# A change to a kernel

A Trainium2 kernel in raw Bass. Each change is traced through the code before it is run; then its result is given, and at the end why.

## The inputs

The reference program's inputs, by name, type and shape:

~~~text
x: float32 [32, 64, 128]
ctx_1024: float32 [32, 1601, 128]
mask_BxS2_bk0: bool [32, 1601]
L0_xattn_ln_x_g: float32 [128]
L0_xattn_ln_x_b: float32 [128]
L0_xattn_ln_l_g: float32 [128]
L0_xattn_ln_l_b: float32 [128]
L0_xattn_Wq: float32 [128, 1024]
L0_xattn_Wkv: float32 [128, 2048]
L0_xattn_Wout: float32 [1024, 128]
L0_xattn_ln_o_g: float32 [128]
L0_xattn_ln_o_b: float32 [128]
L0_attn_Wq: float32 [128, 128]
L0_attn_bq: float32 [128]
L0_attn_Wk: float32 [128, 128]
L0_attn_bk: float32 [128]
L0_attn_Wv: float32 [128, 128]
L0_attn_bv: float32 [128]
L0_attn_Wo: float32 [128, 128]
L0_attn_bo: float32 [128]
L0_attn_slopes: float32 [16]
L0_ffn_clip_x: float32 [1]
L0_ffn_clip_down: float32 [1]
L0_ffn_w_gate: float32 [352, 128]
L0_ffn_w_up: float32 [352, 128]
L0_ffn_w_down: float32 [128, 352]
~~~

## The kernel

This version passes the check below. Parts that the changes do not touch are left out, as marked.

~~~python
import collections
from contextlib import ExitStack
import numpy as np
import concourse.bass as bass
from concourse import mybir
F32 = mybir.dt.float32
F16 = mybir.dt.float16
BF16 = mybir.dt.bfloat16
U8 = mybir.dt.uint8
I32 = mybir.dt.int32
I8 = mybir.dt.int8
ALU = mybir.AluOpType
ACT = mybir.ActivationFunctionType
AX = mybir.AxisListType
B, M, N, D, H, E = 32, 64, 1601, 128, 16, 64
HQ = H * M
PAIRS = B // 2
P = 128
HALF = HQ // 2
LAG = 2
# ... lines 21 to 26 left out
FPAD = 384
# ... lines 28 to 41 left out
class Plan:
    def __init__(self, first, split, at):
        self.own = False
# ... lines 45 to 55 left out
        self.STEPS = len(self.steps)
# ... lines 57 to 62 left out
        odd, inner = self.of_batch(1, at["ODD"]), self.of_queries(at["NEXT"]) + self.of_batch(0, at["EVEN"])
# ... lines 64 to 105 left out
WHOLE = Plan(0, ({0}, {0}), dict(
    STATS={14: (0, 5), 15: (5, 9), 16: (9, 13)}, AGGR=17, RSTD=18, XHAT=20, MASK=21,
    START=dict(QP=[-3, -3], QC=[-2, -2], QL=[-1, -1], T=[0.5, 1.5, 2.5, 3.5], MAX=[11 + m // 3 + 0.5 * (m % 3 > 0) for m in range(32)], MT=23),
    ODD=dict(T=[0.5, 1.5, 2.5, 3.5], MAX=[11 + m // 3 + 0.5 * (m % 3 > 0) for m in range(32)], MT=23),
    NEXT=dict(QP=[5.5, 6.5], QC=[24.5, 26.5], QL=[33.5, 35.5]),
    EVEN=dict(T=[28.5, 29.5, 30.5, 31.5], MAX=[39 + m // 3 + 0.5 * (m % 3 > 0) for m in range(32)], MT=51), XV={8: (0, 3), 9: (3, 6), 10: (6, 9), 11: (9, 11), 12: (11, 13)},
    RDEN=(8, 8),
    MOVE=28, ST1=[10, 11, 14, 15], YN=[13, 17], XB=18, ST2=19, M0=21, P0=21, X1=22, X1B=23, M1=22, P1=23, XH=24, XHT=25, XHT_OUT=26, QKV=27, QKV_OUT=28,
    VBLK=29, KEXP=30, SC=34, ALIBI=[35, 37], SMAX=37, SHIFT=38, EXP=40, PT=[41, 43], PT_OUT=[42, 44],
    PV=45, CX=47, CXT=48, CXT_OUT=49, WO=50, X2=51, P2=51))
WINDOW = Plan(N - 400, ({0, 1, 2, 3, 4}, {0, 1, 2, 3, 4}), dict(
    STATS={4: (0, 4)}, AGGR=4, RSTD=5, XHAT=6, MASK=7,
    START=dict(QP=[-3, -3], QC=[-2, -2], QL=[-1, -1], T=[-2.5], MAX=[1, 1, 2, 2, 3, 3, 4, 4], MT=4.25),
    ODD=dict(T=[0], MAX=[2.5, 3, 3, 3.5, 4, 4, 4.5, 5], MT=6), AHEAD=[15.5],
    NEXT=dict(QP=[0, 0.5], QC=[1.5, 6.5], QL=[8.5, 9.5]),
    EVEN=dict(T=[7.5], MAX=[10.5, 11, 11, 11.5, 12, 12, 12.5, 13], MT=14.25), XV={2: (0, 4)},
    RDEN=(3, 7), MOVE=11, ST1=[3, 4, 5, 6], YN=[7, 7], XB=8, ST2=8, M0=9, P0=9, X1=10, X1B=20, M1=10, P1=11,
    XH=12, XHT=13, XHT_OUT=13, QKV=14, QKV_OUT=14, VBLK=15, KEXP=15.5, SC=17, ALIBI=[18, 20], SMAX=21, SHIFT=23, EXP=24,
    PT=[24, 25], PT_OUT=[24, 25], PV=26, CX=27, CXT=28, CXT_OUT=28, WO=29, X2=30, P2=31.5))
class Drain:
    def __init__(self, own, at):
# ... lines 127 to 138 stand in the diff
    es = ExitStack()
    with es:
        sb = lambda name, shape, dt: es.enter_context(nc.sbuf_tensor(name, shape, dt))
        def happened(value):
# ... lines 143 to 158 left out
        s_last_den = es.enter_context(nc.semaphore("last_den"))
        s_last_rden = es.enter_context(nc.semaphore("last_rden"))
# ... lines 161 to 189 left out
        s_ffn_done = es.enter_context(nc.semaphore("ffn_done"))
# ... lines 191 to 206 left out
        s_latents_moved = es.enter_context(nc.semaphore("latents_moved"))
        s_xb_ready = es.enter_context(nc.semaphore("xb_ready"))
        s_x1b_ready = es.enter_context(nc.semaphore("x1b_ready"))
# ... lines 210 to 217 left out
        s_amaxes = es.enter_context(nc.semaphore("amaxes"))
        s_x2_centred = es.enter_context(nc.semaphore("x2_centred"))
        s_x2_stored = es.enter_context(nc.semaphore("x2_stored"))
# ... lines 221 to 246 left out
        s_xf_ready = es.enter_context(nc.semaphore("xf_ready"))
        s_tsc_shifted = es.enter_context(nc.semaphore("tsc_shifted"))
        s_uc_copied = es.enter_context(nc.semaphore("uc_copied"))
        s_ul_copied = es.enter_context(nc.semaphore("ul_copied"))
        s_st1_done = es.enter_context(nc.semaphore("st1_done"))
# ... lines 252 to 256 left out
        s_x2_ready = es.enter_context(nc.semaphore("x2_ready"))
# ... lines 258 to 311 left out
        wvF = sb("wvF", [P, 2, HQ], F32)
        wout_sb = sb("wout_sb", [P, 8, D], F32)
        arena = sb("arena", [P, 14336], F32)
        x2_all = sb("x2_all", [P, PAIRS, D], F32)
        xf_all = sb("xf_all", [P, PAIRS, D], F32)
        amax = sb("amax", [P, PAIRS], F32)
# ... lines 318 to 337 left out
        z_c = words(0, 2, HQ)
        z_l = words(2048, 2, HQ)
        u_first = words(4096, HQ)
        rdenb = words(5120, 8, 2 * M)
        y_n = words(6144, 8, 2 * M)
# ... lines 343 to 395 left out
        fwT = sb("fwT", [P, 2, FPAD], BF16)
# ... lines 397 to 406 left out
        x2 = sb("x2", [P, D], F32)
# ... lines 408 to 418 left out
        sel = sb("sel", [P, E], F32)
# ... lines 420 to 422 left out
        bank = [es.enter_context(nc.psum_tensor(f"bank{k}", [P, 512], F32)) for k in range(8)]
        ubank, sbank, jbank, abank = bank[0:2], bank[2:4], bank[4:6], bank[6:8]
# ... lines 425 to 434 left out
        LATE_JOBS = sorted(((kind, k) for kind in ("wv", "lt", "aw") for k, at in enumerate(LATE[kind]) if at is not None),
                           key=lambda j: LATE[j[0]][j[1]])
        LATE_BY_ACT = ("wv", "aw")
# ... lines 438 to 441 left out
        def late_done(kind, k):
            by_act = kind in LATE_BY_ACT
            count = sum((j in LATE_BY_ACT) == by_act for j, _ in LATE_JOBS[:late_made(kind, k)])
# ... lines 445 to 451 left out
        def heads_of(t, half, odd):
            at = HALF * odd + 256 * half
            return t[:, :, at:at + 256]
# ... lines 455 to 459 left out
        def background(plan, i, since, s, tail):
            for back in range(2):
                if since > back:
                    tail(plan, i - 1 - back, s + back * 2 * plan.STEPS)
        def drain_pairs(plan, tail, first, end):
            for s in range(first, end):
                if plan is WINDOW:
                    tail(BEFORE_LAST, PAIRS - 2, s)
                tail(LAST_PAIR, PAIRS - 1, s)
        def tail_banks(plan):
            return jbank if plan.own else abank
# ... lines 471 to 477 stand in the diff
        def on_dve(m):
            return m + 1 - on_pool(m)
        block = es.enter_context(nc.Block())
        @block.sync
        def _(sp):
# ... lines 483 to 506 left out
            def den_rows(b, par, pair):
                sp.wait_ge(s_ul_copied, 2 * b + 2)
                sp.wait_ge(s_uc_copied, 2 * b + 2)
                if happened(b):
                    sp.wait_ge(s_rden_ready, b)
                sp.dma_start(dcol[:, 0, :], z_c[127:128, par, :]).then_inc(s_den_col, 16)
                if par == 0:
                    sp.wait_ge(s_latents_moved, pair + 1)
                sp.dma_start(dcol[:, 1, :], z_l[127:128, par, :]).then_inc(s_den_col, 16)
# ... lines 516 to 520 left out
            def rden_spread(b, par):
                sp.wait_ge(s_den_stored, 16 * b + 16)
                row = den_dram[par, :].rearrange("(h c q) -> h c q", h=2, q=M)
                for odd in range(2):
                    sp.dma_start(rdenb[E * odd:E * odd + E, :, M * par:M * par + M], row[odd].partition_broadcast(E)).then_inc(s_den_loaded, 16)
# ... lines 526 to 544 left out
            def load_ffn():
                sp.wait_ge(s_qk_moved[1], 32 * PAIRS - 32)
# ... lines 547 to 550 left out
            def attention(plan):
# ... lines 552 to 554 left out
                sp.dma_start(lat[:, 4:PAIRS, :], x_pairs[:, 4:PAIRS, :]).then_inc(s_in_lat_rest, 16)
# ... lines 556 to 560 left out
                sp.dma_start(wout_sb[:, :, :], wout.rearrange("(c p) n -> p c n", p=P)).then_inc(s_in_wout, 16)
# ... lines 562 to 636 left out
        def _(pool):
# ... lines 638 to 722 left out
            def tail(plan, p, s):
# ... lines 724 to 735 left out
                if s == at["X1B"]:
                    pool.wait_ge(s_x1_ready, p + 1)
                    if happened(p):
                        pool.wait_ge(s_x2_ready, p)
# ... lines 740 to 745 left out
                if s == at["P2"]:
# ... lines 747 to 752 left out
                    if not plan.own:
                        pool.wait_ge(s_x2_centred, p + 1)
                        pool.wait_ge(s_rstd_b, p + 1)
                        g.tensor_tensor(xf_all[:, bass.ds(p, 1), :].rearrange("p o d -> p (o d)"), x2c[:, :], srs[:, 2:3].to_broadcast([P, D]), ALU.mult).then_inc(s_xf_ready, 1)
                        g.tensor_copy(x2_all[:, bass.ds(p, 1), :].rearrange("p o d -> p (o d)"), x2[:, :]).then_inc(s_x2_stored, 1)
            def attention(plan):
# ... lines 759 to 773 left out
                def body(i, since, last):
                    for s in range(2 * plan.STEPS):
# ... lines 776 to 784 left out
                        background(plan, i, since, s, tail)
# ... lines 786 to 789 left out
                    if since:
                        tail(plan, i - 1, 2 * plan.STEPS - 0.5)
                    if last:
                        low_probs(plan, i, 1, plan.STEPS - 1)
                    if since > 1:
                        tail(plan, i - 2, 4 * plan.STEPS - 0.5)
                body(0, 0, False)
                body(1, 1, False)
# ... lines 798 to 804 stand in the diff
            with pool.If(pool.value_load(early_flag[0:1, 0:1], min_val=0, max_val=1) == 0):
# ... lines 806 to 812 stand in the diff
            for j in range(4):
                pool.wait_ge(s_h8_ready, j + 1)
                part = slice(512 * j, 512 * j + 512)
                g.tensor_copy(hq[:, 2, part], h8[:, 2, part]).then_inc(s_hq_ready, 1)
            for j in range(2):
                pool.wait_ge(s_y_scaled, j + 1)
                pool.wait_ge(s_x2_stored, PAIRS - 1)
                g.tensor_tensor(yout[:, j, :], yout[:, j, :], x2_all[:, 4 * j:4 * j + 4, :].rearrange("p a d -> p (a d)"), ALU.add).then_inc(s_y_pool, 1)
        @block.scalar
        def _(act):
            a = nc.scalar
            act.dma_start(mask8[:, :], mask).then_inc(s_in_mask, 16)
            for n, w in enumerate((lnl_g, lnl_b, lnx_g, lnx_b)):
# ... lines 826 to 847 left out
            def setup(plan):
                for kind, k in SETUP:
# ... lines 850 to 852 left out
                    if kind == "mask":
                        view = lambda r, c0, c1: bk[0:r, c0 * B:c1 * B].rearrange("p (c b) -> p b c", b=B)
                        tail = P if plan.PAIRED else plan.TAIL
# ... lines 856 to 860 left out
                    if kind == "wq":
                        a.activation(wq_h[:, HALF * k:HALF * k + HALF], bk[:, :], ACT.Copy, scale=Q_IN).then_inc(s_wq_hi, 1)
# ... lines 863 to 866 left out
            def late_weights(s):
# ... lines 868 to 873 left out
                for kind, k in late_at(s):
# ... lines 875 to 877 left out
                    if kind == "wv":
                        a.activation(wvF[:, k // 2, HALF * (k % 2):HALF * (k % 2) + HALF], bk[:, :], ACT.Copy).then_inc(s_late_act, 1)
# ... lines 880 to 883 left out
            def prep(plan, i, last, t):
                n = 0 if i is None else i + 1
                for job in plan.jobs(i, last):
# ... lines 887 to 896 left out
                    if job.kind == "QC":
# ... lines 898 to 900 left out
                        for odd in range(2):
                            dst = heads_of(qkc_h if i is None else qkn_h, job.index, odd)
                            a.activation(dst, by_batch(both[odd]), ACT.Identity, bias=ident[:, 127:128]).then_inc(s_qk_hi, 1)
                    if job.kind == "QL":
                        for odd in range(2):
                            a.activation(heads_of(qkl_h, job.index, odd), by_batch(both[odd]), ACT.Copy).then_inc(s_qk_hi, 1)
            def probs(plan, i, k, t, part):
# ... lines 908 to 910 left out
                if part == 1:
                    if (k, t) in plan.SPLIT:
# ... lines 913 to 915 left out
                        a.activation(p_all[0:r, (plan.halves_made(0, k, t) - 1) % 2, :], sbank[t % SRING][0:r, :], ACT.Exp, bias=bias).then_inc(s_probs_ready, 1)
# ... lines 917 to 924 left out
                else:
                    a.activation(p32[0:r, slot, :], sbank[t % SRING][0:r, :], ACT.Exp, bias=bias).then_inc(s_probs_ready, 1)
            def copy_context_part(plan, b, pair, k, h):
# ... lines 928 to 930 left out
                a.activation(z_c[:, k, HALF * h:HALF * h + HALF], ubank[h][:, :], ACT.Copy).then_inc(s_uc_copied, 1)
            def copy_latents_part(plan, b, pair, k, h):
                act.wait_ge(s_values_done, b * plan.STEPS + min(h + 1, plan.LAT))
                if k == 0 and happened(pair):
                    act.wait_ge(s_latents_moved, pair)
                dst = u_first if k == 0 else z_l[:, 1, :]
                a.activation(dst[:, HALF * h:HALF * h + HALF], ubank[h][:, :], ACT.Copy).then_inc(s_ul_copied, 1)
            def move_latents(p):
                act.wait_ge(s_ul_copied, 4 * p + 2)
                if happened(2 * p):
                    act.wait_ge(s_yn_done, 2 * p)
                a.activation(z_l[:, 0, :], u_first, ACT.Copy).then_inc(s_latents_moved, 1)
# ... lines 943 to 947 left out
            def drained(plan, p, s):
                self_exp(plan, p, s)
                tail(plan, p, s)
            def tail(plan, p, s):
# ... lines 952 to 982 left out
            def attention(plan):
# ... lines 984 to 1016 left out
                drain_pairs(plan, drained, 0, 12)
# ... lines 1018 to 1022 left out
            drain_pairs(None, drained, 12, DRAIN_STEPS)
# ... lines 1024 to 1031 left out
            for m in range(12):
# ... lines 1033 to 1040 left out
                else:
                    if on_dve(m) > 2:
                        act.wait_ge(s_h_ready, on_dve(m) - 2)
                    a.activation(sil[:, on_dve(m) % 2, :], bank[2 + m % 3][:, :], ACT.Silu, scale=sgu[:, 0, c:c + 1]).then_inc(s_silu_ready, 1)
            for j in range(4):
                act.wait_ge(s_h8_ready, j + 1)
                part = slice(512 * j, 512 * j + 512)
                a.activation(hq[:, 0:2, part], h8[:, 0:2, part], ACT.Copy).then_inc(s_hq_act, 1)
        @block.tensor
        def _(pe):
            mm = nc.tensor.matmul
# ... lines 1052 to 1058 left out
            for k in range(2):
                mm(setup_bank("wq", k)[:, :], fold_map[:, 3, :], wq_sb[:, HALF * k:HALF * k + HALF], start=True, stop=True).then_inc(s_setup_made, 1)
# ... lines 1061 to 1101 left out
            def ffn_weights(plan, t):
                for n, kind, k in ffn_at(t):
                    bk = jbank[n % 2]
                    if n < 2:
                        pe.wait_ge(s_jobs_taken, plan.base(PAIRS - 1) + sum(j.banks for j in plan.LAST))
                    else:
                        pe.wait_ge(s_ffn_done, n - 1)
# ... lines 1109 to 1124 left out
            def make(plan, i, last, job):
# ... lines 1126 to 1139 left out
                if job.kind == "QP":
# ... lines 1141 to 1146 left out
                    for c in range(4 * job.index, 4 * job.index + 4):
                        to, heads = bk[:, (c % 4) * P:(c % 4) * P + P], slice(c * P, c * P + P)
# ... lines 1149 to 1151 left out
                if job.kind in ("QC", "QL"):
                    cl = ("QC", "QL").index(job.kind)
                    if i is None:
                        pe.wait_ge(s_setup_dve, setup_done("wk", 2 * cl + 1))
                        pe.wait_ge(s_mask_made, 1)
                    pe.wait_ge(s_jobs_taken, plan.through(i, last, "QP", None, job.index))
                    for c in range(4 * job.index, 4 * job.index + 4):
                        to = slice((c % 4) * M, (c % 4) * M + M)
# ... lines 1160 to 1163 left out
                if job.kind == "MAX":
                    hq_tile, part = divmod(job.index, plan.PARTS)
# ... lines 1166 to 1172 left out
                    col = slice(hq_tile * P, hq_tile * P + P)
# ... lines 1174 to 1214 left out
            def values(plan, i, k, t):
# ... lines 1216 to 1226 left out
                if tile == 0 and happened(2 * b - 1 + max(halves)):
                    pe.wait_ge(s_uc_copied, 2 * b - 1 + max(halves))
                if tile == 1:
                    pe.wait_ge(s_ul_copied, 2 * b + max(halves) + 1)
# ... lines 1231 to 1244 left out
            def before_self_scores(plan, p, s):
                if s == plan.at["SC"]:
# ... lines 1247 to 1249 left out
                    if not plan.own:
                        pe.wait_ge(s_vblk_ready, p + 1)
                        if happened(p):
                            pe.wait_ge(s_x2_ready, p)
            def transposed_group(m):
                to = (*ubank, *abank)[m]
                if m < 2:
                    pe.wait_ge(s_uc_copied, 2 * B)
                    pe.wait_ge(s_ul_copied, 2 * B)
                if m >= 2:
                    pe.wait_ge(s_x2_ready, PAIRS - 1)
                for c in range(4):
                    pair = 4 * m + c
# ... lines 1263 to 1279 stand in the diff
                        pe.wait_ge(s_latents_moved, p + 1)
                        if not happened(p):
                            pe.wait_ge(*late_done("lt", 2))
                        if happened(p) and not plan.own:
                            pe.wait_ge(s_self_scores, 2 * p - 1)
                    if q == 2 and happened(p) and not plan.own:
                        pe.wait_ge(s_self_scores, 2 * p)
                        if at["X2"] < 2 * plan.STEPS:
                            pe.wait_ge(s_x2_ready, p)
                    for c in (2 * q, 2 * q + 1):
                        for cl, z in enumerate((z_c, z_l)):
                            for odd in range(2):
                                head, col = (2 * c + odd) * E, HALF * odd + c * M
                                op = mm((one, two)[q // 2][E * odd:E * odd + E, (c % 4) * P:(c % 4) * P + P], wvF[:, cl, head:head + E],
                                        z[:, :, col:col + M], start=cl == 0, stop=cl == 1)
                    if q in (1, 3):
                        op.then_inc(s_st1_done, 1)
                if plan.own:
                    for m in (m for m in range(3) if XFT_AT[m] == s):
                        transposed_group(m)
# ... lines 1300 to 1306 stand in the diff
                    pe.wait_ge(s_yn_done, 2 * p + 2)
                    pe.wait_ge(s_in_wout, 16)
                    for c in range(8):
                        op = mm(one[:, 0:D], y_n[:, c, :], wout_sb[:, c, :], start=c == 0, stop=c == 7)
                    op.then_inc(s_attn_a, 1)
                if s == at["XHT"]:
                    pe.wait_ge(s_xh_ready, p + 1)
                    nc.tensor.transpose(one[:, 0:P], xh[:, :], ident[:, :]).then_inc(s_attn_a, 1)
                if s == at["QKV"]:
                    pe.wait_ge(s_xhT_ready, p + 1)
                    mm(one[:, 0:P], awT[:, 0, :], xhT[:, :], start=True, stop=True)
                    op = mm(two[:, 0:P] if plan.own else one[:, P:2 * P], awT[:, 1, :], xhT[:, :], start=True, stop=True)
                    if plan.own:
                        op.then_inc(s_last_key, 1)
                    for k in range(2):
                        for half in range(2):
                            op = mm((sbank[0] if plan.own else one)[64 * half:64 * half + 64, (2 + k) * P:(3 + k) * P], xhT[:, k * M:k * M + M], awT[:, 2, :], start=True, stop=True)
                    op.then_inc(s_attn_a, 1)
                if s == at["SC"]:
                    for hf in range(2):
                        rws = slice(64 * hf, 64 * hf + 64)
                        for k in range(2):
                            op = mm(scores_banks(plan)[hf][64 * k:64 * k + 64, :], qT[rws, k * M:k * M + M], kexp[rws, k, :, :], start=True, stop=True)
                        op.then_inc(s_attn_b, 1)
                for m in (m for m in range(2) if s in at["PT"] and at["PT"][m] == s):
# ... lines 1332 to 1338 stand in the diff
                        op = nc.tensor.transpose(probs_bank(plan, m)[:, c * P:c * P + P], tsc[:, 2 * hp:2 * hp + 2, :].rearrange("p h k -> p (h k)"), ident[:, :])
                    op.then_inc(s_attn_b, 1)
                for g in (g for g in range(2) if plan.own and at["PV"][g] == s):
                    pe.wait_ge(s_pT_ready, 2 * p + g + 1)
                    pe.wait_ge(s_vblk_ready, p + 1)
                    for hp in range(4 * g, 4 * g + 4):
                        for k in range(2):
                            op = mm(two[64 * k:64 * k + 64, 18 * hp:18 * hp + 18], pT[:, hp, k * M:k * M + M], vblk[:, k, hp, :], start=True, stop=True)
                    if g == 1:
                        op.then_inc(s_attn_b, 1)
                if s == at["PV"]:
                    pe.wait_ge(s_pT_ready, 2 * p + 2)
                    pe.wait_ge(s_vblk_ready, p + 1)
                    for k in range(2):
                        for hp in range(8):
                            op = mm(two[64 * k:64 * k + 64, 18 * hp:18 * hp + 18], pT[:, hp, k * M:k * M + M], vblk[:, k, hp, :], start=True, stop=True)
                    op.then_inc(s_attn_b, 1)
                if s == at["CXT"]:
                    pe.wait_ge(s_cx_ready, p + 1)
                    nc.tensor.transpose(two[:, 0:P], cx[:, :], ident[:, :]).then_inc(s_attn_b, 1)
# ... lines 1359 to 1367 stand in the diff
                    prep(plan, None, False, t)
                    prep(plan, None, False, t + 0.25)
                    prep(plan, None, False, t + 0.5)
                def body(i, since, last):
                    for s in range(2 * plan.STEPS):
# ... lines 1373 to 1377 left out
                        if t >= LAG:
                            values(plan, i, k, t - LAG)
                        elif since or k == 1:
                            values(plan, i - 1 + k, 1 - k, t - LAG + plan.STEPS)
                        prep(plan, i, last, s + 0.25)
                        prep(plan, i, last, s + 0.5)
                        background(plan, i, since, s, tail)
# ... lines 1385 to 1390 left out
                pe.wait_ge(*late_done("lt", 3))
                with pe.Fori(2, PAIRS - 1) as i:
                    body(i, 2, False)
# ... lines 1394 to 1401 stand in the diff
            with pe.If(pe.value_load(early_flag[0:1, 0:1], min_val=0, max_val=1) == 0):
                attention(WINDOW)
            with pe.Else():
                attention(WHOLE)
            drain_pairs(None, drained, 12, DRAIN_STEPS)
            pe.wait_ge(s_uc_copied, 2 * B)
            transposed_group(3)
            pe.wait_ge(s_amax_ready, 1)
# ... lines 1410 to 1416 stand in the diff
                if c == 0:
                    pe.wait_ge(s_xqT_ready, tg + 1)
                if happened(m - 2):
                    pe.wait_ge(s_silu_ready, m - 2)
                if m - 3 in POOL_TILES:
                    pe.wait_ge(s_up_copied, on_pool(m - 3))
                elif m >= 3:
# ... lines 1424 to 1433 stand in the diff
                for c4 in range(4):
                    for c, (f0, n) in enumerate(FC):
                        at = (4 * j + c4) * P
                        op = mm(bank[(0, 1, 2, 3)[j]][:, c4 * D:c4 * D + D], hq[0:n, c, at:at + P], fwdT[0:n, c, :], start=c == 0, stop=c == 2)
                op.then_inc(s_down_made, 1)
        @block.vector
        def _(dve):
            v = nc.vector
            def link(op):
                link.count += 1
                op.then_inc(s_dve_link, 1)
                dve.wait_ge(s_dve_link, link.count)
# ... lines 1446 to 1464 left out
            v.tensor_reduce(early[0:B, 0:1], mask8[:, 0:WINDOW.FIRST], AX.X, ALU.max).then_inc(s_early_max, 1)
# ... lines 1466 to 1468 left out
            v.tensor_reduce(early[0:1, 1:2], setup_bank("early", 0)[0:1, 0:B], AX.X, ALU.max).then_inc(s_early_top, 1)
# ... lines 1470 to 1479 left out
            def setup(plan):
                latents_centred(0)
                for kind, k in SETUP_LO:
# ... lines 1483 to 1490 left out
                    if kind == "wk":
                        dve.wait_ge(s_wk_hi, k + 1)
                        part = slice(4 * (k % 2), 4 * (k % 2) + 4)
# ... lines 1494 to 1527 left out
            def ffn_weights(t):
# ... lines 1529 to 1546 left out
                for n, kind, k in ffn_at(t):
                    bk = jbank[n % 2]
                    dve.wait_ge(s_ffn_made, n + 1)
                    if kind == "fw":
                        v.tensor_copy(fwT[:, k, 0:FF], bk[:, :].bitcast(BF16)[:, 0:FF]).then_inc(s_ffn_done, 1)
                    if kind == "fwd":
                        v.tensor_copy(fwdT[:, 0:2, :].rearrange("p c d -> p (c d)"), bk[:, :].bitcast(BF16)[:, 0:2 * P])
                        v.tensor_copy(fwdT[0:96, 2, :], bk[0:96, :].bitcast(BF16)[:, 2 * P:3 * P]).then_inc(s_ffn_done, 1)
                    if kind == "wd":
                        v.tensor_copy(wdrow[:, :], bk[:, 0:D]).then_inc(s_ffn_done, 1)
# ... lines 1557 to 1578 left out
            def prep(plan, i, last, t):
                n = 0 if i is None else i + 1
                for job in plan.jobs(i, last):
# ... lines 1582 to 1592 left out
                    if job.kind == "QP":
                        dve.wait_ge(s_qk_hi, n * QJOBS + QP_HI[job.index])
                        part = lambda q: q[:, 4 * job.index:4 * job.index + 4, :].rearrange("p c t -> p (c t)")
                        v.scalar_tensor_tensor(part(q_l), bk[:, :], Q_OUT, part(q_h), ALU.mult, ALU.subtract).then_inc(s_jobs_taken, 1)
                    if job.kind == "QC":
                        for odd in range(2):
                            dve.wait_ge(s_qk_hi, n * QJOBS + QC_HI[job.index] + odd)
                            hi, lo = (qkc_h, qkc_l) if i is None else (qkn_h, qkn_l)
                            v.scalar_tensor_tensor(heads_of(lo, job.index, odd), by_batch(both[odd]), ident[:, 127:128], heads_of(hi, job.index, odd), ALU.add, ALU.subtract).then_inc(s_jobs_taken, 1)
                    if job.kind == "QL":
                        for odd in range(2):
                            dve.wait_ge(s_qk_hi, n * QJOBS + QL_HI[job.index] + odd)
                            v.tensor_tensor(heads_of(qkl_l, job.index, odd), by_batch(both[odd]), heads_of(qkl_h, job.index, odd), ALU.subtract).then_inc(s_jobs_taken, 1)
                    if job.kind == "MAX":
                        hq_tile, part = divmod(job.index, plan.PARTS)
                        width = 512 if part < plan.PARTS - 1 else plan.KEYS - 512 * part + M
                        v.tensor_reduce(mx[:, hq_tile, part:part + 1], bk[:, 0:width], AX.X, ALU.max).then_inc(s_jobs_taken, 1)
                        if job.index == 8 * plan.PARTS - 1:
                            dve.wait_ge(s_jobs_taken, g + 1)
                            v.tensor_reduce(negm[:, :], mx[:, :, 0:plan.PARTS], AX.X, ALU.max, negate=True).then_inc(s_negm_ready, 1)
# ... lines 1613 to 1618 left out
            def normalise(plan, b, k, t):
                if t == plan.at["RDEN"][k]:
# ... lines 1621 to 1623 left out
                    v.tensor_reduce(rcol[:, :], dcol[:, :, :].rearrange("p z c -> p c z"), AX.X, ALU.add).then_inc(s_dsum_ready, 1)
                    dve.wait_ge(s_dsum_ready, b + 1)
                    v.reciprocal(rcol[:, :], rcol[:, :]).then_inc(s_rden_ready, 1)
# ... lines 1627 to 1632 left out
            def self_context(plan, p, s):
                at, two = plan.at, tail_banks(plan)[1]
                if s == at["CX"]:
                    dve.wait_ge(s_attn_b, p * 7 + 5)
                    src = two[:, 0:8 * 18].rearrange("p (a b e) -> p a b e", b=2, e=AE + 1)
                    v.reciprocal(sden[:, :, :].unsqueeze(3), src[:, :, :, AE:AE + 1]).then_inc(s_sden_ready, 1)
# ... lines 1639 to 1641 left out
            def second_norm(plan, p, s):
                if s == plan.at["XH"]:
                    dve.wait_ge(s_rstd_a, p * 2 + 2)
                    centred(xh[:, :], x1[:, :], 1).then_inc(s_xh_ready, 1)
            def drained(plan, p, s):
                self_context(plan, p, s)
                second_norm(plan, p, s)
                tail(plan, p, s)
                final(plan, p, s)
            def tail(plan, p, s):
# ... lines 1652 to 1659 stand in the diff
                        dve.wait_ge(s_den_loaded, 64 * p + 32)
                    else:
                        dve.wait_ge(s_den_loaded, 64 * p + 64)
                    if plan.own:
# ... lines 1664 to 1670 stand in the diff
                if s == at["X1"]:
                    dve.wait_ge(s_moments_a, p * 2 + 1)
                    v.scalar_tensor_tensor(t1[:, :], projected, smv[:, 0, 0:1], rows["go"][:, :], ALU.subtract, ALU.mult).then_inc(s_x1_link, 1)
                    dve.wait_ge(s_rstd_a, p * 2 + 1)
# ... lines 1675 to 1677 left out
                if s == at["M1"]:
                    dve.wait_ge(s_x1_ready, p + 1)
                    moments(x1[:, :], 1).then_inc(s_moments_a, 1)
                if s == at["VBLK"]:
# ... lines 1682 to 1698 left out
                for hf in (hf for hf in range(2) if s in at["ALIBI"] and at["ALIBI"][hf] == s):
# ... lines 1700 to 1702 left out
                    if plan.own:
                        part, top = tsc[:, 8 * hf:8 * hf + 8, :], smax[:, 8 * hf:8 * hf + 8]
                        dve.wait_ge(s_self_scores, 2 * p + 1 + hf)
                        v.tensor_reduce(top, part, AX.X, ALU.max).then_inc(s_smax_ready, 1)
                        dve.wait_ge(s_smax_ready, p + 1 + hf)
                        v.tensor_tensor(part, part, top.unsqueeze(2).to_broadcast([P, AH // 2, M]), ALU.subtract).then_inc(s_tsc_shifted, 1)
                if s == at["SMAX"]:
                    dve.wait_ge(s_self_scores, 2 * p + 2)
                    v.tensor_reduce(smax[:, :], tsc[:, :, :], AX.X, ALU.max).then_inc(s_smax_ready, 1)
# ... lines 1712 to 1730 stand in the diff
                    ahead(plan, 0, 0, t)
                    rows_normalised(plan, 0, 0, t, 0, plan.CH)
                for t in (-3, -2.5, -2, -1):
                    prep(plan, None, False, t)
# ... lines 1735 to 1740 left out
                def body(i, since, last):
                    for s in range(2 * plan.STEPS):
# ... lines 1743 to 1759 left out
                        background(plan, i, since, s, tail)
# ... lines 1761 to 1764 left out
                        if last:
                            ffn_weights(s - plan.STEPS + WINDOW.STEPS)
                body(0, 0, False)
                body(1, 1, False)
# ... lines 1769 to 1775 stand in the diff
                attention(WINDOW)
# ... lines 1777 to 1783 stand in the diff
            v.tensor_reduce(fst[0:1, 1:2], bank[0][0:1, 0:P], AX.X, ALU.max).then_inc(s_xmax_one, 1)
            dve.wait_ge(s_xmax_ready, 1)
            link(v.tensor_scalar(fst[:, 2:3], bank[0][:, P:P + 1], sig[:, 0:1], 1.0 / QMAX, ALU.mult, ALU.mult))
            v.reciprocal(fst[:, 3:4], fst[:, 2:3]).then_inc(s_xscale_ready, 1)
            dve.wait_ge(s_xscale_ready, 1)
            dve.wait_ge(s_groups_out, 2)
            def quantised(m):
                part = slice(512 * m, 512 * m + 512)
                if m == 0:
                    link(v.tensor_scalar(xq32[:, part], xfT[:, part], fst[:, 3:4], MAGIC, ALU.mult, ALU.add))
# ... lines 1794 to 1796 left out
                v.tensor_scalar(xqT[:, part], xqT[:, part], -QMAX - 1.0, None, ALU.max).then_inc(s_xqT_ready, 1)
# ... lines 1798 to 1819 left out
            v.tensor_reduce(fst[:, 4:5], hmax[:, :], AX.X, ALU.max).then_inc(s_hmax_ready, 1)
            dve.wait_ge(s_hmax_row, 1)
            v.tensor_reduce(fst[0:1, 5:6], bank[0][0:1, 0:P], AX.X, ALU.max).then_inc(s_hmax_one, 1)
            dve.wait_ge(s_hgmax_ready, 1)
            link(v.tensor_scalar(fst[:, 6:7], bank[0][:, P:P + 1], sig[:, 1:2], 1.0 / QMAX, ALU.mult, ALU.mult))
            v.reciprocal(fst[:, 7:8], fst[:, 6:7]).then_inc(s_hscale_ready, 1)
            dve.wait_ge(s_hscale_ready, 1)
            for j in range(4):
                part = slice(512 * j, 512 * j + 512)
                v.tensor_scalar(h8[:, :, part], hT[:, :, part], fst[:, 7:8], None, ALU.mult).then_inc(s_h8_ready, 1)
                if j == 0:
                    link(v.tensor_scalar(wdrow[:, :], wdrow[:, :], fst[:, 6:7], None, ALU.mult))
            for j in range(4):
                dve.wait_ge(s_down_made, j + 1)
                y = yout[:, j, :].rearrange("p (a d) -> p a d", a=4)
                v.tensor_tensor(y, bank[j][:, :].rearrange("p (a d) -> p a d", a=4), wdrow[:, :].unsqueeze(1).to_broadcast([P, 4, D]), ALU.mult).then_inc(s_y_scaled, 1)
                if j >= 2:
                    dve.wait_ge(s_y_scaled, j + 1)
                    dve.wait_ge(s_x2_stored, PAIRS - 1)
# ... lines 1839 to 1855 left out
~~~

## The check

Each version is built for the chip and then run in the instruction-level simulator with its race detector on. The run must end, and the outputs must be finite and agree with the reference within bounds. A version can fail by a data race, a semaphore race, a deadlock, NaN or inf, wrong values, a read of memory that it has not written, or a refusal by the build. The simulator fills memory that was never written with NaN and refuses most reads of bytes that still belong to an earlier tile. The race detector takes semaphore waits and drains, with what follows from them, as order. Queue order serves between TensorE's matmuls and transposes, except in the row-tile case below; on another engine it does not order a compute instruction's write after an earlier compute instruction's read, whatever the distance. It also counts as data races, when nothing orders them, two engines on one PSUM bank and 32-partition quadrant, reads included; two matmuls from different row tiles of one tiling mode into one bank and quadrant; and two Pool instructions in which different Q7 cores both read or both write the same 16 partitions, the cores being counted from each operand's start partition. A wait on an engine's compute instruction covers its earlier compute instructions. Most reads of SBUF or PSUM bytes last written under another tensor's name are refused, padding included.

## Change 1, to the kernel above

~~~diff
--- before.py
+++ after.py
@@ -127,12 +127,12 @@
         self.own, self.at, self.STEPS = own, collections.defaultdict(lambda: -1, at), WINDOW.STEPS
 NEVER = dict(ST1=[], YN=[], ALIBI=[], PT=[], PT_OUT=[])
 BEFORE_LAST = Drain(False, dict(
-    NEVER, X1B=1, SC=-2, ALIBI=[1, 1], SMAX=1, SHIFT=2, EXP=2, PT=[5, 5], PT_OUT=[5, 5], PV=6, CX=8, CXT=9, CXT_OUT=9, WO=10, X2=11, P2=12))
+    NEVER, X1B=1, SC=-2, ALIBI=[1, 1], SMAX=1, SHIFT=2, EXP=2, PT=[5, 5], PT_OUT=[5, 5], PV=6, CX=8, CXT=9, CXT_OUT=9, WO=10, X2=14, P2=15))
 LAST_PAIR = Drain(True, dict(
-    XB=1, DEN=0, ST1=[1, 1, 1, 1], RDEN=[1, 2], YN=[1, 2], ST2=[3, 4], M0=5, P0=5, X1=6, M1=6, P1=6, XH=7, XHT=7, XHT_OUT=7, QKV=8, QKV_OUT=8,
-    KEXP=9, VBLK=10, SC=11, ALIBI=[12, 13], X1B=13, HALF_EXP=[12, 14], PT=[13, 14], PT_OUT=[13, 15],
-    PV=[15, 16], CX=17, CXT=18, CXT_OUT=18, WO=19, X2=20, P2=20, AMAX=16, XF=21))
-XFT_AT, XFT_OUT = [2, 2, 12], [2, 2]
+    XB=1, DEN=0, ST1=[], RDEN=[1, 2], YN=[1, 2], ST2=[3, 4], M0=5, P0=5, X1=6, M1=6, P1=6, XH=7, XHT=7, XHT_OUT=7, QKV=8, QKV_OUT=8,
+    KEXP=9, VBLK=10, SC=11, ALIBI=[12, 13], X1B=13, HALF_EXP=[12, 13], PT=[13, 14], PT_OUT=[14, 15],
+    PV=[15, 16], CX=17, CXT=18, CXT_OUT=18, WO=19, X2=20, P2=20, AMAX=14, XF=21))
+XFT_AT, XFT_OUT = [5, 5, 17], [5, 5]
 DRAIN_STEPS = 22
 def program(nc, x, ctx, mask, lnx_g, lnx_b, lnl_g, lnl_b, wq, wkv, wout, lno_g, lno_b,
             a_wq, a_bq, a_wk, a_bk, a_wv, a_bv, a_wo, a_bo, slopes, clip_x, clip_d, w_gate, w_up, w_down, out):
@@ -471,7 +471,7 @@
         def scores_banks(plan):
             return ubank if plan.own else abank
         def probs_bank(plan, m):
-            return sbank[m] if plan.own else abank[1]
+            return sbank[m] if plan.own else abank[m] if plan is BEFORE_LAST else abank[1]
         POOL_TILES = (1, 4, 7)
         def on_pool(m):
             return sum(n <= m for n in POOL_TILES)
@@ -798,7 +798,7 @@
                 with pool.Fori(2, PAIRS - 1) as i:
                     body(i, 2, False)
                 body(PAIRS - 1, 2, True)
-                drain_pairs(plan, tail, 0, 14)
+                drain_pairs(plan, tail, 0, 16)
             pool.wait_ge(s_consts, 1)
             latents_rstd(0)
             pool.wait_ge(s_early_ready, 1)
@@ -806,7 +806,7 @@
                 attention(WINDOW)
             with pool.Else():
                 attention(WHOLE)
-            drain_pairs(None, tail, 14, DRAIN_STEPS)
+            drain_pairs(None, tail, 16, DRAIN_STEPS)
             for m in POOL_TILES:
                 pool.wait_ge(s_up_copied, on_pool(m))
                 g.tensor_tensor(hT[:, m % 3, 512 * (m // 3):512 * (m // 3) + 512], pool_up, pool_sil, ALU.mult).then_inc(s_h_pool, 1)
@@ -1263,17 +1263,34 @@
                     pe.wait_ge(s_xf_ready, pair + 1)
                     op = nc.tensor.transpose(to[:, c * P:c * P + P], xf_all[:, pair, :], ident[:, :])
                 op.then_inc(s_groups_made, 1)
+            def heads_of(p, g, k):
+                for c in range(4 * g, 4 * g + 4):
+                    for cl, z in enumerate((z_c, z_l)):
+                        for odd in range(2):
+                            head, col = (2 * c + odd) * E, HALF * odd + c * M
+                            op = mm(jbank[g][E * odd:E * odd + E, (c % 4) * P + k * M:(c % 4) * P + k * M + M], wvF[:, cl, head:head + E],
+                                    z[:, k, col:col + M], start=cl == 0, stop=cl == 1)
+                return op
+            def even_heads(p, g):
+                pe.wait_ge(s_ffn_done, 4)
+                pe.wait_ge(s_uc_copied, 4 * p + 2)
+                pe.wait_ge(s_ul_copied, 4 * p + 2)
+                pe.wait_ge(s_latents_moved, p + 1)
+                heads_of(p, g, 0)
             def tail(plan, p, s):
                 at = plan.at
                 one, two = tail_banks(plan)
                 if plan.own and s == at["DEN"]:
-                    pe.wait_ge(s_ffn_done, 4)
                     pe.wait_ge(s_uc_copied, 4 * p + 4)
                     pe.wait_ge(s_ul_copied, 4 * p + 4)
-                    for cl, z in enumerate((z_c, z_l)):
-                        for odd in range(2):
-                            op = mm(sbank[0][E * odd:E * odd + E, :], sel[:, :], z[:, 1, HALF * odd:HALF * odd + HALF], start=cl == 0, stop=cl == 1)
-                    op.then_inc(s_last_den, 1)
+                    for g in range(2):
+                        part = slice(HALF // 2 * g, HALF // 2 * g + HALF // 2)
+                        for cl, z in enumerate((z_c, z_l)):
+                            for odd in range(2):
+                                op = mm(sbank[g][E * odd:E * odd + E, part], sel[:, :], z[:, 1, HALF * odd + part.start:HALF * odd + part.stop], start=cl == 0, stop=cl == 1)
+                        op.then_inc(s_last_den, 1)
+                    for g in range(2):
+                        heads_of(p, g, 1).then_inc(s_st1_done, 1)
                 for q in (q for q in range(4) if s in at["ST1"] and at["ST1"][q] == s):
                     if q == 0:
                         pe.wait_ge(s_uc_copied, 4 * p + 4)
@@ -1300,7 +1317,7 @@
                 for g in (g for g in range(2) if plan.own and at["ST2"][g] == s):
                     pe.wait_ge(s_yn_done, 2 * p + g + 1)
                     for c in range(4 * g, 4 * g + 4):
-                        op = mm(sbank[1][:, 0:D], y_n[:, c, :], wout_sb[:, c, :], start=c == 0, stop=c == 7)
+                        op = mm(sbank[0][:, 0:D], y_n[:, c, :], wout_sb[:, c, :], start=c == 0, stop=c == 7)
                     if g == 1:
                         op.then_inc(s_attn_a, 1)
                 if s == at["ST2"]:
@@ -1332,7 +1349,7 @@
                     if m == 0 and at["PT"][0] >= 2 * plan.STEPS:
                         pe.wait_ge(s_yn_done, 2 * p + 4)
                     pe.wait_ge(s_sprobs_ready, p + 1 + (m if plan.own else 0))
-                    if m == 1 and not plan.own:
+                    if m == 1 and not plan.own and plan is not BEFORE_LAST:
                         pe.wait_ge(s_pT_ready, 2 * p + 1)
                     for c in range(4):
                         hp = 4 * m + c
@@ -1359,9 +1376,14 @@
                 if s == at["WO"]:
                     pe.wait_ge(s_cxT_ready, p + 1)
                     mm(two[:, 0:P], cxT[:, :], awT[:, 3, :], start=True, stop=True).then_inc(s_attn_b, 1)
+            def keep_busy(count, to):
+                for _ in range(count):
+                    mm(to[:, :], fwT[:, 0, 0:P], fwT[:, :, :].rearrange("p a f -> p (a f)")[:, 0:512], start=True, stop=True)
             def drained(plan, p, s):
                 before_self_scores(plan, p, s)
                 tail(plan, p, s)
+                if plan.own:
+                    keep_busy({12: 10, 17: 2, 19: 10}.get(s, 0), sbank[1])
             def attention(plan):
                 setup(plan)
                 for t in range(-3, plan.STEPS):
@@ -1394,8 +1416,11 @@
                 body(PAIRS - 1, 2, True)
                 for t in range(plan.STEPS - LAG, plan.STEPS):
                     values(plan, PAIRS - 1, 1, t)
+                    if t == plan.STEPS - LAG:
+                        even_heads(PAIRS - 1, 0)
                     if plan is WINDOW and t == plan.STEPS - LAG:
                         drained(BEFORE_LAST, PAIRS - 2, BEFORE_LAST.at["SC"])
+                even_heads(PAIRS - 1, 1)
                 pe.wait_ge(s_probs_ready, B * plan.STEPS)
                 drain_pairs(plan, drained, 0, 12)
             pe.wait_ge(s_early_ready, 1)
@@ -1410,7 +1435,7 @@
             nc.tensor.transpose(bank[0][0:1, 0:P], fst[:, 0:1], ident[:, :]).then_inc(s_xmax_row, 1)
             pe.wait_ge(s_xmax_one, 1)
             mm(bank[0][:, P:P + 1], ones[0:1, :], fst[0:1, 1:2], start=True, stop=True).then_inc(s_xmax_ready, 1)
-            pe.wait_ge(s_x2_ready, PAIRS)
+            keep_busy(6, bank[2])
             for m in range(12):
                 tg, c = divmod(m, 3)
                 rows = slice(P * c, P * c + P)
@@ -1424,10 +1449,12 @@
                     pe.wait_ge(s_h_ready, on_dve(m - 3))
                 mm(bank[2 + m % 3][:, :], fwT[:, 0, rows], xqT[:, 512 * tg:512 * tg + 512], start=True, stop=True).then_inc(s_gate_made, 1)
                 mm(up_bank[m % 3][:, :], fwT[:, 1, rows], xqT[:, 512 * tg:512 * tg + 512], start=True, stop=True).then_inc(s_up_made, 1)
+            keep_busy(14, abank[0])
             pe.wait_ge(s_hmax_ready, 1)
             nc.tensor.transpose(bank[0][0:1, 0:P], fst[:, 4:5], ident[:, :]).then_inc(s_hmax_row, 1)
             pe.wait_ge(s_hmax_one, 1)
             mm(bank[0][:, P:P + 1], ones[0:1, :], fst[0:1, 5:6], start=True, stop=True).then_inc(s_hgmax_ready, 1)
+            keep_busy(9, abank[0])
             for j in range(4):
                 pe.wait_ge(s_hq_ready, j + 1)
                 pe.wait_ge(s_hq_act, j + 1)
@@ -1652,8 +1679,8 @@
                 at = plan.at
                 one, two = tail_banks(plan)
                 for g in (g for g in range(2) if plan.own and at["RDEN"][g] == s):
-                    dve.wait_ge(s_last_den, 1)
-                    v.reciprocal(rdenb[:, 4 * g:4 * g + 4, M:2 * M], sbank[0][:, 256 * g:256 * g + 256].rearrange("p (c q) -> p c q", c=4)).then_inc(s_last_rden, 1)
+                    dve.wait_ge(s_last_den, g + 1)
+                    v.reciprocal(rdenb[:, 4 * g:4 * g + 4, M:2 * M], sbank[g][:, 256 * g:256 * g + 256].rearrange("p (c q) -> p c q", c=4)).then_inc(s_last_rden, 1)
                 for g in (g for g in range(2) if s in at["YN"] and at["YN"][g] == s):
                     dve.wait_ge(s_st1_done, 2 * p + g + 1)
                     if plan.own:
@@ -1664,7 +1691,7 @@
                         dve.wait_ge(s_last_rden, g + 1)
                     v.tensor_tensor(y_n[:, 4 * g:4 * g + 4, :].rearrange("p c t -> p (c t)"), (one, two)[g][:, :],
                                     rdenb[:, 4 * g:4 * g + 4, :].rearrange("p c t -> p (c t)"), ALU.mult).then_inc(s_yn_done, 1)
-                projected = sbank[1][:, 0:D] if plan.own else one[:, 0:D]
+                projected = sbank[0][:, 0:D] if plan.own else one[:, 0:D]
                 if s == at["M0"]:
                     dve.wait_ge(s_attn_a, p * 3 + 1)
                     moments(projected, 0).then_inc(s_moments_a, 1)
@@ -1712,19 +1739,21 @@
                 if s == at["X2"]:
                     dve.wait_ge(s_attn_b, p * 7 + 7)
                     dve.wait_ge(s_x1b_ready, p + 1)
+                    if plan.own:
+                        dve.wait_ge(s_x2_stored, PAIRS - 1)
                     v.tensor_tensor(x2[:, :], two[:, 0:D], x1b[:, :], ALU.add).then_inc(s_x2_ready, 1)
                     dve.wait_ge(s_x2_ready, p + 1)
                     moments(x2[:, :], 2).then_inc(s_moments_b, 1)
             def final(plan, p, s):
                 if plan.own and s == plan.at["AMAX"]:
-                    dve.wait_ge(s_xf_ready, PAIRS - 1)
-                    v.tensor_reduce(amax[:, 0:PAIRS - 1], xf_all[:, 0:PAIRS - 1, :], AX.X, ALU.max, apply_absolute_value=True)
+                    dve.wait_ge(s_xf_ready, PAIRS - 2)
+                    v.tensor_reduce(amax[:, 0:PAIRS - 2], xf_all[:, 0:PAIRS - 2, :], AX.X, ALU.max, apply_absolute_value=True)
                 if plan.own and s == plan.at["XF"]:
                     v.tensor_copy(x2_all[:, p, :], x2[:, :])
                     dve.wait_ge(s_rstd_b, p + 1)
                     centred(xf_all[:, p, :], x2[:, :], 2).then_inc(s_xf_ready, 1)
                     dve.wait_ge(s_xf_ready, p + 1)
-                    v.tensor_reduce(amax[:, p:p + 1], xf_all[:, p, :], AX.X, ALU.max, apply_absolute_value=True).then_inc(s_amaxes, 1)
+                    v.tensor_reduce(amax[:, p - 1:p + 1], xf_all[:, p - 1:p + 1, :], AX.X, ALU.max, apply_absolute_value=True).then_inc(s_amaxes, 1)
             def attention(plan):
                 setup(plan)
                 for t in range(plan.at["XHAT"], plan.STEPS):
@@ -1769,7 +1798,7 @@
                 with dve.Fori(2, PAIRS - 1) as i:
                     body(i, 2, False)
                 body(PAIRS - 1, 2, True)
-                drain_pairs(plan, drained, 0, 15)
+                drain_pairs(plan, drained, 0, 17)
             dve.wait_ge(s_early_ready, 1)
             links = link.count
             with dve.If(dve.value_load(early_flag[0:1, 0:1], min_val=0, max_val=1) == 0):
@@ -1777,7 +1806,7 @@
             link.count = links
             with dve.Else():
                 attention(WHOLE)
-            drain_pairs(None, drained, 15, DRAIN_STEPS)
+            drain_pairs(None, drained, 17, DRAIN_STEPS)
             dve.wait_ge(s_amaxes, 1)
             v.tensor_reduce(fst[:, 0:1], amax[:, :], AX.X, ALU.max).then_inc(s_amax_ready, 1)
             dve.wait_ge(s_xmax_row, 1)
~~~

### Trace

1. The diff, hunk by hunk.
- Tables: BEFORE_LAST X2 11→14, P2 12→15. LAST_PAIR ST1 emptied, HALF_EXP, PT_OUT and AMAX moved. XFT_AT [5,5,17], XFT_OUT [5,5].
- `probs_bank`: BEFORE_LAST uses `abank[m]`.
- Pool drain split 14→16.
- PE: new `heads_of`, `even_heads` into `jbank[g]`. DEN split over `sbank[0]` and `sbank[1]`. Odd heads made at DEN. ST2 moves to `sbank[0]`. The pT wait is dropped for BEFORE_LAST.
- `keep_busy` fillers go to `sbank[1]`, `bank[2]` and `abank[0]`. The wait on `s_x2_ready, PAIRS` is removed.
- DVE: reciprocal per bank, `projected` in `sbank[0]`, new `s_x2_stored` wait, amax split 14+2, drain split 15→17.

2. Step coverage. PE still splits at 12. BEFORE_LAST's last PE step is WO=10, so it is inside. DVE needs X2=14 and gets 0..16. Pool needs P2=15 and gets 0..15. The scalar split stays at 12. Does the scalar engine have work at X2 or P2? The old P2=12 was already outside its range, so nothing there was needed. Its tail lines are left out, and an X2 branch cannot be seen. Step 746's block on Pool is followed by waits on `s_x2_centred` and `s_rstd_b`, which fits Pool making both.

3. Does Pool at 13 deadlock? Own X1B waits `s_x2_ready` 15, given by DVE at 14. DVE before that needs `s_attn_b` 7*14+7=105 (PE, WO at 10) and `s_x1b_ready` 15 (Pool at 1). Own ALIBI on DVE at 12 and 13 needs scores from PE at 11. None of the printed waits needs Pool past 13. No cycle.

4. `even_heads(15, 0)` runs after body(15), when t = STEPS-2. It waits `s_ffn_done` 4, `s_uc_copied` 62, `s_ul_copied` 62 and `s_latents_moved` 16. The move waits `s_yn_done` 30, pair 14's, made during body(15). In WINDOW, MOVE=11 lies in that body, in WHOLE 28 of 56. DVE runs `ffn_weights` inside the body. All four can be met before PE's last values step.
In the attention, `z_c[:, 0, :]` and `z_l[:, 0, :]` have no later writer, since batch 31 writes index 1.

5. Accumulation in `jbank[g]`. Each matmul writes 64 columns at (c%4)*128 + 64k. For c=0, k=0: `start` on partitions 0-63, `start` on 64-127, then the two adding ones. The halves are in different quadrants, so neither clears the other's bits. Does the k=1 `start` hurt k=0? The Trainium skill's PSUM page says it clears bits over the bank and quadrants, not data, and all k=0 sums are finished. Columns 0..511 are all written. Operands are 128 rows deep, so there are no row tiles.
`s_st1_done` gets 31 and 32, as YN waits (2p+g+1). Matmuls complete in program order, so the wait covers the even half.

6. The name `heads_of`. Inside the tensor function it now hides `heads_of(t, half, odd)`. Printed uses of the old one are in the scalar and vector functions, which still see the outer one. In PE's `make` the printed code uses a plain `heads` slice. PE's left-out score lines cannot be checked.

7. DEN: part g is columns 256g..256g+255 of `sbank[g]`, and RDEN reads exactly `sbank[g][:, 256*g:256*g+256]` after `s_last_den` g+1. PE may write `sbank[1]` while DVE reads `sbank[0]`: different banks. Old scores there are released by `s_probs_ready, B * plan.STEPS` before the drain.
ST2 writes `sbank[0][:, 0:128]`. Is the reciprocal's read done? PE waits `s_yn_done` 31, and YN waits `s_last_rden`. Closed.
QKV writes `sbank[0]` columns 256..511 at 8. X1's read of columns 0..127 precedes XH, and PE waits `s_xh_ready`. PT m=0 overwrites the bank at 13, after VBLK (10) and ALIBI (12) on DVE through the probabilities wait.

8. BEFORE_LAST PT: both scores banks are `abank`. ALIBI at 1 reads both before exp, and PT waits `s_sprobs_ready`. So neither transpose overwrites unread scores. PV writes `abank[1]` only after `s_pT_ready` 2p+2. The reader of PT is left out. `probs_bank` is a shared function, so it would follow.

9. Groups 0 and 1 at 5 write `ubank` after uc and ul 64. SC writes `ubank` at 11. The copy-out is unprinted. If it is on the scalar queue, it precedes QKV_OUT=8. Group 2 goes to `abank[0]` at 17, after `s_x2_ready` 15, so BEFORE_LAST is finished with it.

10. `keep_busy` in the drain, `sbank[1]`: at 12 the denominator was read (ST2 waited `s_yn_done` 32). At 17 PE has waited `s_pT_ready` 32 in PV at 16, so the PT m=1 copy is done. At 19 nothing reads it. Operands: fwT 0..511 flattened covers padding columns up to 383. Is that padding written? The gate matmul for c=2 already reads `fwT[:, 0, 256:384]`, so it is; the writer and its order are unprinted. `s_ffn_done` 4 covers the DVE copies. bf16 operands and 512 fp32 columns are legal.

11. `keep_busy(6, bank[2])`: after `s_amax_ready`, all `sbank[0]` readers are done. The removed wait on `s_x2_ready` 16 is implied: DVE's amax reduce comes after own X2, and PE waited `s_amax_ready` 1.

12. `keep_busy(14, abank[0])` after m=11. Could DVE still read `abank[0]` as an up bank? `up_bank` is left out. XFT_OUT has only two entries and DVE waits `s_groups_out` 2 before branching on m in `quantised`. So group 2 seems to stay in `abank[0]` until quantised, which would make it a poor up bank. `bank[0]`, `bank[1]` and `bank[5]` are free by then. By m=9 PE has waited `s_xqT_ready` 4, so group 2's read is done. This fits, but is not proven.

13. x2 and amax. Pool reads x2 of pair 14 at 15, and DVE overwrites it at 20 after the new `s_x2_stored` 15. That also orders Pool's fifteen `s_xf_ready` increments before DVE's sixteenth, so `s_xf_ready` 14 and 16 have one meaning each. AMAX fills columns 0..13 and XF fills 14..15 after `s_xf_ready` 16. The final reduce waits `s_amaxes`.

14. Every printed access closes. The riskiest new access is the filler into `abank[0]`, supported by the `s_xqT_ready` 4 wait but dependent on the unseen `up_bank`. The next is the jbank split, closed by `s_ffn_done` 4 and finished k=0 groups. The forecast is a pass. If it fails, a PSUM data race at the fillers is the likeliest form.

Verdict before the run: it passes the check (chance of passing: 77 in 100).

### Result

The version passed the check. It also gave the right result on a Trainium2 chip.

## Why change 1 passed

A near version failed with a data race:

~~~text
RaceCondition: Single-core race (core 0)
WRITE(x2) without proper synchronization with prior op READ(x2) which is Pool instruction #702, but this WRITE is only synchronized with Pool instructions through #697.
Prior Instruction I-1311 :  PL TensorCopy out=[dt.float32@x2_all_set+1792:[[2048, 128], [1, 128]]] in=[dt.float32@x2_set:[[128, 128], [1, 128]]]  update:S[x2_stored]++1
Current Instruction I-12617 : DVE TensorTensor wait:S[x1b_ready]>=16 out=[dt.float32@x2_set:[[128, 128], [1, 128]]] in=[dt.float32@bank5_set:[[512, 128], [1, 128]], dt.float32@x1b_set:[[128, 128], [1, 128]]] op=AluOpType.add  update:S[x2_ready]++1
~~~

From that version to this one:

~~~diff
--- before.py
+++ after.py
@@ -1740,4 +1740,6 @@
                     dve.wait_ge(s_attn_b, p * 7 + 7)
                     dve.wait_ge(s_x1b_ready, p + 1)
+                    if plan.own:
+                        dve.wait_ge(s_x2_stored, PAIRS - 1)
                     v.tensor_tensor(x2[:, :], two[:, 0:D], x1b[:, :], ALU.add).then_inc(s_x2_ready, 1)
                     dve.wait_ge(s_x2_ready, p + 1)
~~~

The easiest place to break is the single tile `x2`. BEFORE_LAST moves from `P2=12` to `P2=15`, so Pool's last read of pair 14's `x2`, the `g.tensor_copy` into `x2_all`, now comes after Pool's LAST_PAIR step `X1B=13`. In the kernel before the change, P2 at 12 preceded that X1B, and a wait on an engine's compute instruction covers its earlier compute instructions. DVE's `dve.wait_ge(s_x1b_ready, p + 1)`, value 16, therefore covered the copy.

With P2 at 15 it no longer does. The near version's message shows this. DVE's add waits `S[x1b_ready]>=16` and is ordered with Pool only through #697, while the read of `x2` is #702. That read writes at offset 1792 = 14 × 128, which is pair 14.

The differing lines, `if plan.own: dve.wait_ge(s_x2_stored, PAIRS - 1)`, wait for 15 increments, the fifteenth being that copy's own. Pool's pair 14 normalisation stands before the copy, so its `s_xf_ready` increment is covered too, before DVE adds the sixteenth.

There is no cycle. Pool's P2 at 15 needs DVE's pair 14 X2 at 14, and DVE's own X2 waits at 20. The rule comes from the check's text and the message. The chip run separately gave the right result.

The trace in hindsight. The forecast was right. Step 13 decided it: it names the read of `x2` at 15, the overwrite at 20 and the wait for 15 between them. It does not say that the old order, P2 at 12 before X1B at 13, had carried the protection.

Step 12 rested on the left-out `up_bank`, and step 14 ranked that filler as the riskiest access. Step 2 on the scalar engine, step 4 on where the latents are moved and on 56 steps, step 6 on the tensor engine's score lines, step 8 on the reader of PT, step 9 on the copy-out of the groups and step 10 on the padding of `fwT` also rested on left-out lines. The pass settles for the simulator that none of these makes the check fail.

To carry over. When a schedule table moves a tile's last read on one engine past the instruction whose semaphore the next writer waits on, check that the writer now waits on the read itself or on something after it.
